# A change to a kernel

A Trainium2 kernel in raw Bass. Each change is traced through the code before it is run; then its result is given, and at the end why.

## The inputs

From the reference program:

~~~python
kernel_name = 'mk_macaron_d1_jaxref_r8_4b6b0a'
~~~

The reference program's inputs, by name, type and shape:

~~~text
L0_attn_x: float32 [1, 2048, 256]
L0_attn_w_project: float32 [768, 256]
L0_attn_w_out: float32 [256, 256]
L0_ffn_gate_W_packed: int32 [2048, 128]
L0_ffn_gate_scales: float32 [2048, 8]
L0_ffn_up_W_packed: int32 [2048, 128]
L0_ffn_up_scales: float32 [2048, 8]
L0_ffn_down_W_packed: int32 [256, 1024]
L0_ffn_down_scales: float32 [256, 64]
~~~

## The kernel

This version passes the check below. Parts that the changes do not touch are left out, as marked.

~~~python
import concourse.bass as bass
from concourse import mybir
from contextlib import ExitStack
def macaron_block(nc, x, w_project, w_out, gate_packed, gate_scales, up_packed, up_scales,
                  down_packed, down_scales, out):
    f32, f16, i32 = mybir.dt.float32, mybir.dt.float16, mybir.dt.int32
    ALU, ACT, AX = mybir.AluOpType, mybir.ActivationFunctionType, mybir.AxisListType
    P = 128
    T, D = x.shape[1], x.shape[2]
    F = gate_packed.shape[0]
    BLK = D // gate_scales.shape[1]
    HEADS, HD = 16, D // 16
    TT = T // P
    CT = 512
    NCH = T // CT
    TPC = CT // P
    NT = F // P
    KT = D // P
    NJ = NT // 2
    EPS = 1e-5
    GH = 4
    NG = HEADS // GH
    NPAIR = HEADS // 2
    BIG = 30000.0
    MSCALE = 256.0
    MSCALE_PAIR = 0x5C005C00
    EXP_SCALE = float(HD) ** -0.5
    X_POW, W_POW, P_POW, V_POW = 11, 12, 14, 6
    I_POW = -8
    FP4_POW = 14
    ctx = ExitStack()
    with ctx:
        def sb(name, shape, dt):
            return ctx.enter_context(nc.sbuf_tensor(name, shape, dt))
        def sem(name):
            return ctx.enter_context(nc.semaphore(name))
        xres = sb("xres", [P, TT * D], f32)
        xT = [sb(f"xT{k}", [P, 2, KT, CT], f16) for k in range(2)]
        wg = sb("wg", [P, 2, KT, F], f16)
        wu = sb("wu", [P, 2, KT, F], f16)
        wd = sb("wd", [P, NT, 2 * D], f16)
        wp = sb("wp", [P, 2, KT, 3 * D], f16)
        wo = sb("wo", [P, KT, 2 * D], f16)
        v1 = sb("v1", [P, TT, HEADS, HD + 1], f32)
        ident = sb("ident", [P, P], f32)
        big_id = sb("big_id", [P, P // 2], f16)
        tri_a = sb("tri_a", [P, 2, P], f16)
        tri_b = sb("tri_b", [P, 2, P], f16)
        sg = sb("sg", [P, NT, D // BLK], f32)
        su = sb("su", [P, NT, D // BLK], f32)
        sd = sb("sd", [P, KT, F // BLK], f32)
        amax = sb("amax", [P, 5], f32)
        amax_top = sb("amax_top", [P, 1], f32)
# ... lines 54 to 71 left out
        recip = su[:, 4:8, :].rearrange("p a b -> p (a b)").rearrange("p (r k) -> p r k", r=2)
        m_split = sb("m_split", [P, 2, 2, 2, 8], f16)
        m_rows = sd[0:32, :, :].rearrange("r k b -> r (k b)").bitcast(f16).rearrange("r (g q) -> r g q", g=2)
        ident16 = sb("ident16", [P, P], f16)
        oT = sb("oT", [P, NG, CT], f32)
        qreg = [sb(f"qreg{k}", [P, NPAIR, CT], f16) for k in range(2)]
        kreg = sb("kreg", [P, NPAIR, T], f16)
        inter = sb("inter", [P, 2, NT, CT], f16)
        wreg = sb("wreg", [P, 8, CT], f32)
        p_ring = inter[:, :, :, :].rearrange("p s n t -> p (s n t)").bitcast(f32)\
            .rearrange("p (k a q) -> p k a q", k=8, a=2)
        att = inter[:, 1, 14:16, :].rearrange("p n t -> p (n t)").bitcast(f32).rearrange("p (r d) -> p r d", r=2)
        attT = inter[:, 0, 14:16, :].rearrange("p n t -> p (n t)")\
            .rearrange("p (r s k q) -> p r s k q", r=2, s=2, k=KT)
        kflat = kreg[:, :, :].rearrange("p a t -> p (a t)").bitcast(i32)
        gate_nat, up_nat, down_nat = (kflat[:, k * 2048:(k + 1) * 2048] for k in range(3))
        proj_nat = kflat[:, 6144:6144 + 1536].bitcast(f32)
        out_nat = kflat[:, 7680:8192].bitcast(f32)
        code_pair = [[oT[:, 2 * k + m, :].bitcast(i32) for m in range(2)] for k in range(2)]
        v_flat = v1[:, :, :, :].rearrange("p a h e -> p (a h e)")
        vals = [v_flat[:, 1024 * k:1024 * (k + 1)] for k in range(4)]
        gelu_ring = wreg[:, 0:3, :]
        prod_ring = wreg[:, 3:6, :]
        yn = wreg[:, 6:8, :].rearrange("p a b -> p (a b)").rearrange("p (n d) -> p n d", d=D)
        qk_flat = oT[:, :, :].bitcast(f16).rearrange("p a b -> p (a b)").rearrange("p (s m t) -> p s m t", s=2, m=4)
        qk_dram = nc.dram_tensor("qk_split", [2, 4, P, T], f16, kind="Internal").ap()
        ps = ctx.enter_context(nc.psum_tensor("ps", [P, 8 * 512], f32))
        def bank(b, n=512, at=0):
            return ps[:, 512 * b + at:512 * b + at + n]
        s_scales, s_down_in = sem("scales_in"), sem("down_packed_in")
        s_packed = [[sem(f"{m}_packed_in{q}") for q in range(4)] for m in ("gate", "up")]
        s_proj_in, s_out_in = sem("proj_in"), sem("w_out_in")
        s_x = [sem(f"x_in{k}") for k in range(NCH)]
        s_x_back = sem("x_in0_back")
        s_yn_first, s_xt_first, s_xh_first = sem("first_normalised"), sem("first_half_transposed"), sem("first_half_high")
        s_const = sem("constants")
        s_pool = sem("pool_step")
        s_dve = sem("dve_step")
        s_amax, s_amax_rows = sem("amax"), sem("amax_in_rows")
        s_amax_diag, s_amax_all = sem("amax_on_diagonal"), sem("amax_on_all_partitions")
# ... lines 112 to 131 left out
        block = ctx.enter_context(nc.Block())
        NPIECE = 4
# ... lines 134 to 136 left out
        W_BANKS = 3
        GROUP_AT = (0, 0, 1, 1, 3, 4, 6, 6, 11, 12, 13, 13, 16, 18, 18, 21, 22, 24, 26, 26, 28, 29, 29, 31, 31, 31)
        DECODE_AT = (0, 0, 1, 3, 6, 10, 13, 14, 20, 23)
        OTHER_AT = {10: ("statistics", 0), 12: ("statistics", 1), 14: ("statistics", 2), 16: ("statistics", 3),
# ... lines 141 to 156 left out
        NGRP = NG * NCH
        MAIN = [("ffn", 1), ("ffn", 2), ("attention", 0), ("ffn", 3), ("attention", 1), ("ffn", 4), ("attention", 2),
                ("ffn", 5), ("attention", 3), ("ffn", 6), ("ffn", 7)]
        JOBS = [(0, "x"), (1, "x"), (0, "ffn"), (2, "x"), (1, "ffn"), (3, "x"), (2, "ffn"), (0, "attention"),
                (3, "ffn"), (1, "attention"), (2, "attention"), (3, "attention")]
        INPUT_JOB = [0, 1, 3, 5, 7, 9, 10, 11]
        SLOTTED = ("max", "rows", "o", "split", "project", "transpose", "qk", "v")
        def max_units(c, g):
            return [(TPC * c + q, hp, CT * part, min(CT, P * (TPC * c + q + 1) - CT * part), part)
                    for q in range(TPC) for part in range(c + 1) for hp in range(2)]
        def the_order():
            order = []
            pe, act, dve, pool = 0.0, 0.0, 0.0, 0.0
            mode, solo, turn, ring = None, True, 0, 0
            bank_end, end = [0.0] * 8, {("transpose", 1): 0.0}
            gelu_end, prod_end, inter_end, exp_end = {}, {}, {}, []
            pv_next, pv_in_bank = 0, 0.0
            LAG = 0.35
            FFN_UNITS = 36
# ... lines 176 to 180 left out
            COST = {"rows": (0.1, 0.35), "o": (0.25, 1.0), "split": (0.3, 1.15), "project": (0.8, 1.2),
                    "transpose": (1.0, 1.25), "qk": (2.6, 1.3), "v": (2.6, 1.25)}
            def run(kind, cost, ready=0.0):
                nonlocal pe, mode
                pe = max(pe, ready) + (0.1 if kind != mode else 0.0) + cost
                mode = kind
            def banks_of(kind):
                if solo:
                    return ((4, 5), (6, 7))[turn]
                return tuple(5 + (ring + k) % 3 for k in range(2 if kind == "max" else 1))
            def cost_of(item):
                kind, n, u = item
                return 0.03 + u[3] / 2400 + 0.07 * (u[4] == n // NG) if kind == "max" else COST[kind][0]
            def start_of(item):
                kind, n, u = item
                if kind in ("negate", "statistics"):
                    return 0.0
                ready = {"max": ("stacks", n // NG), "rows": ("negate", n), "o": ("copy", NG * (n // TPC) + NG - 1),
                         "split": ("o", n), "project": ("split", n), "transpose": ("normal", n)}.get(kind)
                if kind in ("qk", "v"):
                    ready = ("transpose", 2 + 2 * n)
                return max([end.get(ready, 1e9)] + [bank_end[b] for b in banks_of(kind)])
# ... lines 203 to 239 left out
            def fill_ffn():
                done = 0
                while done < 2:
                    for queue in (chain, project_in, todo):
                        if queue and start_of(queue[-1]) <= pe + 0.05 and (queue[-1][0] != "max" or dve <= pe + 2.0):
                            done += queue[-1][0] not in ("negate", "statistics", "rows")
                            put(queue.pop())
                            break
                    else:
                        return
            def ffn(cc):
                nonlocal pe, act, dve, pool, solo, turn
                solo, turn = True, 0
                bank_end[4] = max(bank_end[4], pv_in_bank)
                act += 1.3
                job = INPUT_JOB[cc + 1] if cc + 1 < 2 * NCH else None
                asked = job is None
                if cc <= NCH:
                    project_in[:] = [("v", cc - 1, None), ("qk", cc - 1, 1), ("qk", cc - 1, 0), ("transpose", 2 * cc, None),
                                     ("statistics", 2 * cc, None)]
                for n in range(NT):
                    for kind in ("gate", "up"):
                        b = n % 2 + (0 if kind == "gate" else 2)
                        ready = (gelu_end if kind == "gate" else prod_end).get((cc, n - 2), bank_end[b])
                        run("full", 1.3, max(ready, end["transpose", INPUT_JOB[cc]]))
                        order.append((kind, cc, n, None))
                        if kind == "gate":
                            act = gelu_end[cc, n] = max(act, pe + LAG, inter_end.get((cc, n - 3), 0.0)) + 0.69
# ... lines 268 to 276 left out
                    if not asked and n >= 6 and not chain and len(project_in) < 4:
                        put(("statistics", job, None))
                        asked = True
                while project_in:
                    put(project_in.pop())
                act = max(act, prod_end[cc, NT - 1]) + 0.62
                pool = inter_end[cc, NT - 1] = max(pool, act) + 1.15
                if job is not None:
                    if not asked:
                        put(("statistics", job, None))
                    put(("transpose", job, None))
                for m in range(TPC):
                    for k in range(4):
                        ready = inter_end[cc, 4 * k + 3] if m == 0 else 0.0
                        run("full", 1.3, max(ready, gelu_end[cc, 14 + m] if m < 2 else prod_end[cc, 12 + m]))
                        order.append(("down", cc, (m, k), None))
                        if k == 3:
                            dve = bank_end[m] = max(dve, pe + LAG) + 1.0
                        fill_ffn()
            def pv():
                nonlocal pe, act, pv_next, pv_in_bank
                n, c, g, j = steps[pv_next]
                w, last = CT - max(0, P * (j - TPC * c)), j == TPC * (c + 1) - 1
                ready = max(exp_end[2 * pv_next + 1], max(pv_in_bank, bank_end[4]) if j == 0 else 0.0)
                run("columns", 0.03 + 4 * w / 2400, ready)
                order.append(("pv", pv_next, last, None))
                if last:
                    act = end["copy", n] = pv_in_bank = max(act, pe + LAG) + 0.62
                pv_next += 1
            def pace(now, place_now):
# ... lines 307 to 310 left out
                for n in range(now + 1, NGRP):
# ... lines 312 to 316 left out
                    due = max(due, rest / max(1, pairs + guests))
                return due
            def fill_attention(until, credit):
                while todo:
                    item = todo[-1]
                    start, late = start_of(item), 0.9 if credit >= 1 else 0.0
                    if item[0] == "negate" or start <= pe + max(0.05, late) and \
                            max(start, pe) + cost_of(item) <= until + late:
                        credit -= item[0] == "max"
                        put(todo.pop())
                    else:
                        break
                return credit
            def attention(c):
                nonlocal pe, act, solo, ring
# ... lines 332 to 334 left out
                for n in range(NG * c, NG * c + NG):
# ... lines 336 to 339 left out
                    for t in range(first_step[n], last_step):
                        j = steps[t][3]
                        w = CT - max(0, P * (j - TPC * c))
                        for hp in range(2):
# ... lines 344 to 346 left out
                            exp_end.append(act)
                            order.append(("scores", t, hp, None))
                            if hp == 1 and pv_next < t:
                                pv()
                            credit = fill_attention(bank_end[2 - b], credit + pace(n, (t, hp)))
                while pv_next < last_step:
                    pv()
                for kind, q in (("o", 0), ("o", 1), ("split", 0), ("o", 2), ("split", 1), ("project", 0), ("o", 3),
                                ("split", 2), ("project", 1), ("split", 3), ("project", 2), ("project", 3)):
                    chain.append((kind, TPC * c + q, None))
                chain.reverse()
            for kind, k in MAIN:
                (ffn if kind == "ffn" else attention)(k)
            return order
        order = the_order()
        slots = [(kind, n, u, at) for kind, n, u, at in order if kind in SLOTTED]
        written = {(kind, n): k + 1 for k, (kind, n, _, _) in enumerate(slots) if kind != "max"}
        def in_two(kind, at):
            return kind == "max" and at not in ((4, 5), (6, 7))
        freed_at, place, reads, latest = [], {}, 0, {}
        for kind, n, u, at in slots:
            freed_at.append(max(latest.get(b, 0) for b in at))
            for k, b in enumerate(at):
                latest[b] = reads + (k + 1 if in_two(kind, at) else 1)
            reads += 2 if in_two(kind, at) else 1
            if kind != "max":
                place[kind, n] = reads
        before, seen = [], {"pairs": 0, "groups": 0, "downs": TPC, "slots": 0, "low": 0, "projected": 0}
        for kind, n, u, at in order:
            before.append(dict(seen))
            if kind == "scores":
                seen["pairs"] += 1
            elif kind == "pv" and u:
                seen["groups"] += 1
            elif kind == "down" and u[1] == 3:
                seen["downs"] += 1
            elif kind in SLOTTED:
                seen["slots"] += 1
                if 4 in at:
                    seen["low"] = sum(2 if in_two(x[0], x[3]) else 1 for x in slots[:seen["slots"]])
                if kind == "project":
                    seen["projected"] = seen["slots"]
        def load_packed(queue, m, q):
            dst, src = ((gate_nat, gate_packed), (up_nat, up_packed))[m]
            queue.dma_start(dst[:, 512 * q:512 * q + 512],
                            src.rearrange("(q p r) c -> q p (r c)", p=P, r=TPC)[q]).then_inc(s_packed[m][q], 16)
        def load_scales(queue, dst, src):
            queue.dma_start(dst[:, :, :].rearrange("p (q r) b -> p q (r b)", r=TPC),
                            src.rearrange("(q p r) b -> p q (r b)", p=P, r=TPC)).then_inc(s_scales, 16)
        def load_x(queue, c, tiles, landed):
            queue.dma_start(xres[:, TPC * D * c + D * tiles.start:TPC * D * c + D * tiles.stop]
                            .rearrange("p (n d) -> p n d", d=D),
                            x[0, CT * c + P * tiles.start:CT * c + P * tiles.stop, :]
                            .rearrange("(n p) d -> p n d", p=P)).then_inc(landed, 16)
        ones_row = half_sum[0:3, 0, 0:P]
        @block.sync
        def _(sp):
            load_scales(sp, sg, gate_scales)
            load_packed(sp, 0, 0)
            load_x(sp, 0, slice(2, TPC), s_x_back)
            for q in range(1, NPIECE):
                load_packed(sp, 0, q)
            sp.dma_start(down_nat.rearrange("p (k c) -> p k c", k=KT),
                         down_packed.rearrange("(k p) c -> p k c", p=P)).then_inc(s_down_in, 16)
            sp.dma_start(proj_nat.rearrange("p (m d) -> p m d", d=D),
                         w_project.rearrange("(m p) d -> p m d", p=P)).then_inc(s_proj_in, 16)
            sp.dma_start(out_nat.rearrange("p (m d) -> p m d", d=D),
                         w_out.rearrange("(m p) d -> p m d", p=P)).then_inc(s_out_in, 16)
            for k in range(1, NCH):
                load_x(sp, k, slice(0, TPC), s_x[k])
            def stack_source(c, m0, half, part):
                return qk_dram[part, m0:m0 + 2, :, CT * c:CT * (c + 1)]\
                    .rearrange("m (p a d) t -> a d (m p) t", a=2, d=HD)[half]
            def spread(c):
                cols = slice(CT * c, CT * (c + 1))
                sp.wait_ge(s_slot_read, place["qk", c])
                sp.dma_start(qk_dram[:, :, :, cols].rearrange("s m p t -> p s m t"), qk_flat).then_inc(s_qk_out, 16)
                if c == 0:
                    sp.wait_ge(s_ones, 6)
                sp.wait_ge(s_qk_out, 16 * (c + 1))
                for half in range(2):
                    for row in range(3):
                        r = 64 * half + HD * row
                        sp.dma_start(kreg[r:r + HD, :, cols],
                                     stack_source(c, 2, half, (0, 0, 1)[row])).then_inc(s_kstack[c], 16)
                if c >= 2:
                    sp.wait_ge(s_score, 2 * first_step[NG * (c - 1)])
                for half in range(2):
                    for row in range(3):
                        r = 64 * half + HD * row
                        sp.dma_start(qreg[c % 2][r:r + HD, :, :],
                                     stack_source(c, 0, half, (0, 1, 0)[row])).then_inc(s_qstack[c], 16)
            def load_maxima(n):
                c, g = n // NG, n % NG
                sp.wait_ge(s_slot_read, place["rows", n])
                for a in range(2):
                    r = 64 * a + 3 * HD
                    dst = qreg[c % 2][r:r + 2, 2 * g:2 * g + 2, :].rearrange("r a t -> r (a t)")
                    sp.dma_start(dst.rearrange("r (k q) -> r k q", q=P),
                                 m_rows[16 * a:16 * a + 16, n % 2, :]).then_inc(s_mdma[n % 2], 16)
            def store(c):
                sp.wait_ge(s_resid, 1 + TPC * (NCH + c + 1))
                sp.dma_start(out[0, CT * c:CT * (c + 1), :].rearrange("(n p) d -> p n d", p=P),
                             xres[:, TPC * D * c:TPC * D * (c + 1)].rearrange("p (n d) -> p n d", d=D))\
                  .then_inc(s_store, 16)
            for kind, n, u, at in order:
                if kind == "v":
                    spread(n)
                elif kind == "rows":
                    load_maxima(n)
                elif kind == "down" and n >= NCH and u == (TPC - 1, 3):
                    store(n - NCH)
            sp.wait_ge(s_store, 16 * NCH)
        def normalise(pool, own, job, chunk):
            pool.wait_ge(s_stats, job + 1)
            own(pool.tensor_scalar(neg_mean[:, :], mv[:, :, 0], -1.0, None, ALU.mult))
            own(pool.tensor_scalar(rstd[:, :], mv[:, :, 1], EPS, 2.0 ** (-2 * X_POW), ALU.add, ALU.mult))
            own(pool.tensor_tensor(rstd[:, :], rstd[:, :], minus_half[:, :], ALU.pow))
            if not job:
                pool.sem_inc(s_rstd, 1)
                return
            if job < 3:
                pool.wait_ge(s_xt, job)
            else:
                pool.wait_ge(s_slot, written["transpose", job - 1])
            for n in range(TPC):
                last = pool.tensor_scalar(yn[:, n, :], xres[:, D * (TPC * chunk + n):D * (TPC * chunk + n + 1)],
                                          neg_mean[:, n:n + 1], rstd[:, n:n + 1], ALU.add, ALU.mult)
            last.then_inc(s_yn, 1)
        @block.gpsimd
        def _(pool):
            step = [0]
            def own(ins):
                ins.then_inc(s_pool, 1)
                step[0] += 1
                pool.wait_ge(s_pool, step[0])
            own(pool.memset(ones_row, 1.0))
            own(pool.memset(ident[:, :], 0.0))
            pool.affine_select(out=ident[:, :], in_=ident[:, :], compare_op=ALU.not_equal, fill=1.0,
                               base=0, pattern=[[-1, P]], channel_multiplier=1).then_inc(s_const, 1)
            own(pool.memset(minus_half[:, :], -0.5))
            own(pool.memset(ident16[:, :], 0.0))
            own(pool.affine_select(out=ident16[:, :], in_=ident16[:, :], compare_op=ALU.not_equal, fill=1.0,
                                   base=0, pattern=[[-1, P]], channel_multiplier=1))
            pool.wait_ge(s_scales, 48)
            def decoded(n):
                m, q = pieces[n]
                pool.wait_ge(s_code, n + 1)
                if n >= 4:
                    pool.wait_ge(s_wt, 2 * (n - 4) + 2)
                rows = 4 if m < 2 else KT
                codes = [c.bitcast(f16).rearrange("p (r j two) -> p r j two", r=rows, two=2)[:, :, :, 1]
                         for c in code_pair[n % 2]]
                scales = (sg[:, 4 * q:4 * q + 4, :], su[:, 4 * q:4 * q + 4, :], sd[:, :, 16 * q:16 * q + 16])[m]
                for k in range(2):
                    dst = vals[n % 4].rearrange("p (r k j) -> p r k j", r=rows, k=2)[:, :, k, :]\
                        .rearrange("p r (b e) -> p r b e", e=BLK // 2)
                    last = pool.tensor_tensor(
                        dst, codes[k].rearrange("p r (b e) -> p r b e", e=BLK // 2),
                        scales.unsqueeze(3).to_broadcast(list(dst.shape)), ALU.mult)
                last.then_inc(s_vals, 1)
            decoded(0)
            normalise(pool, own, 0, 0)
            decoded(1)
            for kind, n in first:
                if kind == "decode":
                    decoded(n)
                elif kind == "up":
                    pool.wait_ge(s_ihigh, n + 1)
                    pool.tensor_tensor(inter[:, 1, n, :], prod_ring[:, n % 3, :], inter[:, 0, n, :],
                                       ALU.subtract).then_inc(s_inter, 1)
                elif kind == "normalise":
                    normalise(pool, own, n, JOBS[n][0])
            pool.wait_ge(s_wt, len(groups))
            H = P // 2
            v_half, k_quarter = TT * HEADS * (HD + 1) // 2, NPAIR * T // 2 // 4
            def constants(k):
                if k < 2:
                    pool.memset(v_flat[:, v_half * k:v_half * k + v_half], 1.0).then_inc(s_ones, 1)
                elif k < 6:
                    pool.memset(kflat[:, k_quarter * (k - 2):k_quarter * (k - 1)], MSCALE_PAIR).then_inc(s_ones, 1)
                    if k == 5:
                        pool.memset(tri_a[:, :, :], -BIG)
                        pool.memset(tri_b[:, :, :], -BIG)
                        own(pool.memset(big_id[:, :], 0.0))
                elif k < 8:
                    a = k - 6
# ... lines 534 to 537 left out
                    for u in range(2):
                        pool.affine_select(out=tri_a[rows, u, :], in_=tri_a[rows, u, :], compare_op=ALU.is_gt, fill=0.0,
                                           base=H * u, pattern=[[-1, P]], channel_multiplier=1)
                        last = pool.affine_select(out=tri_b[rows, u, :], in_=tri_b[rows, u, :], compare_op=ALU.is_gt,
                                                  fill=0.0, base=-H * u, pattern=[[1, P]], channel_multiplier=-1)
                    last.then_inc(s_const, 1)
                    pool.wait_ge(s_const, 2 + a)
            for (kind, n, u, at), had in zip(order, before):
                if kind == "statistics":
                    normalise(pool, own, n, JOBS[n][0])
                elif kind == "up":
                    k = n * NT + u
# ... lines 550 to 556 left out
        def w_bank(k):
            return bank(4 + k % W_BANKS)
        def group_banks(k):
            kind, j = groups[k]
            src = w_bank(k).rearrange("p (k n) -> p k n", k=KT)
            if kind in ("gate", "up", "proj"):
                w = {"gate": wg, "up": wu, "proj": wp}[kind]
                return src, [w[:, s, :, 256 * j:256 * j + 256] for s in range(2)]
            w, a = (wd, 2 * j) if kind == "down" else (wo, 0)
            return src, [w[:, a:a + 2, D * s:D * s + D] for s in range(2)]
        MATRIX = ("gate", "up", "down", "proj", "out")
        def factor(k):
            m = MATRIX.index(groups[k][0])
            return mul_w[:, m:m + 1]
        def down_bank(n):
            return bank(n)
        HALF = CT // 2
        XT_BANKS = [bank(6 + h).rearrange("p (k t) -> p k t", k=KT) for h in range(2)]
        def copy_o(act, n, t):
            c, g = n // NG, n % NG
            if g == 0:
                act.wait_ge(s_qk_out, 16 * min(c + 2, NCH))
                if c:
                    act.wait_ge(s_slot, written["o", TPC * c - 1])
            act.wait_ge(s_pv, t)
            act.activation(oT[:, g, :], bank(4), ACT.Copy).then_inc(s_o, 1)
        @block.scalar
        def _(act):
# ... lines 585 to 587 left out
            for q in range(NPIECE):
                load_packed(act, 1, q)
            act.wait_ge(s_const, 1)
            act.activation(gelu_ring[:, 2, 0:1], ident[:, 0:1], ACT.Gelu_apprx_tanh)
            act.sem_inc(s_gelu, 1)
            def weights_high(k):
                src, (high, _) = group_banks(k)
                act.wait_ge(s_wt, k + 1)
                act.wait_ge(s_scaled, 1 if groups[k][0] in MATRIX[:3] else 2)
                act.activation(high, src, ACT.Copy, scale=factor(k)).then_inc(s_wh, 1)
            def x_high_half(half):
                act.activation(xT[0][:, 0, :, HALF * half:HALF * half + HALF], XT_BANKS[half], ACT.Copy)\
                   .then_inc(s_xh if half else s_xh_first, 1)
            def first_chunk():
                for kind, n in first:
                    if kind == "gate":
# ... lines 604 to 607 left out
                        if n >= 2:
                            high(0, n - 2)
                    elif kind == "weights":
                        weights_high(n)
                high(0, NT - 2)
                high(0, NT - 1)
                act.wait_ge(s_xt, 2)
                x_high_half(0)
                x_high_half(1)
            def high(cc, n, projected=0):
                k = cc * NT + n
                act.wait_ge(s_prod, k + 2)
                if n == 0:
                    act.wait_ge(s_down_done, 1 + TPC * cc)
                if n == NT - 2 and projected:
                    act.wait_ge(s_slot, projected)
                act.activation(inter[:, 0, n, :], prod_ring[:, n % 3, :], ACT.Copy).then_inc(s_ihigh, 1)
# ... lines 625 to 632 left out
            for (kind, n, u, at), had in zip(order, before):
# ... lines 634 to 647 left out
                elif kind == "gate":
# ... lines 649 to 653 left out
                    if u:
                        high(n, u - 1, had["projected"])
                elif kind == "up" and u == NT - 1:
                    high(n, u, had["projected"])
                elif kind == "transpose":
                    act.wait_ge(s_slot, slot + 1)
                    act.activation(xT[JOBS[n][1] == "ffn"][:, 0, :, :],
                                   ps[:, 512 * at[0]:512 * at[0] + 1024].rearrange("p (k t) -> p k t", k=KT),
                                   ACT.Copy).then_inc(s_xh, 1)
                elif kind == "qk":
                    if n and u == 0:
                        act.wait_ge(s_qk_out, 16 * n)
                        if n >= 2:
                            act.wait_ge(s_slot, written["o", TPC * (n - 2) + TPC - 1])
                    act.wait_ge(s_slot, slot + 1)
                    act.activation(qk_flat[:, 0, 2 * u:2 * u + 2, :],
                                   ps[:, 512 * at[0]:512 * at[0] + 1024].rearrange("p (m t) -> p m t", m=2),
                                   ACT.Copy, scale=s_qk[:, 0:1]).then_inc(s_qkh, 1)
                slot += kind in SLOTTED
        @block.vector
        def _(dve):
            step = [0]
            def own(ins):
                ins.then_inc(s_dve, 1)
                step[0] += 1
                dve.wait_ge(s_dve, step[0])
            dve.sem_inc(s_prod, 1)
            dve.sem_inc(s_resid, 1)
            dve.wait_ge(s_scales, 48)
            for k, s in enumerate((sg, su, sd)):
                last = dve.tensor_reduce(amax[:, k:k + 1], s[:, :, :].rearrange("p a b -> p (a b)"), AX.X,
                                         ALU.max, apply_absolute_value=True)
            last.then_inc(s_amax, 1)
            def statistics(chunk, n):
                dve.bn_stats(stats[:, n, :], xres[:, bass.ds(chunk * (TPC * D) + n * D, D)]).then_inc(s_dve, 1)
            def aggregate():
                for n in range(TPC):
                    last = dve.bn_aggr(mv[:, n, :], stats[:, n, :])
                last.then_inc(s_stats, 1)
            def weights_low(k):
                src, (high, low) = group_banks(k)
                dve.wait_ge(s_wh, k + 1)
                dve.scalar_tensor_tensor(out=low, in0=src, scalar=factor(k), in1=high, op0=ALU.mult,
                                         op1=ALU.subtract).then_inc(s_wl, 1)
            def decode(n):
                m, q = pieces[n]
                if m < 2:
                    dve.wait_ge(s_packed[m][q], 16)
                elif q == 0:
                    dve.wait_ge(s_down_in, 16)
                nat = (gate_nat, up_nat, down_nat)[m]
                if m < 2:
                    w = nat[:, 512 * q:512 * q + 512]
                else:
                    w = nat.rearrange("p (k c) -> p k c", k=KT)[:, :, 256 * q:256 * q + 256]
                def like(t):
                    return t if m < 2 else t.rearrange("p (k c) -> p k c", k=KT)
                if n >= 2:
                    dve.wait_ge(s_vals, n - 1)
                for k in range(2):
                    dve.tensor_scalar(like(code_pair[n % 2][k]), w, 28 - 4 * k, 3, ALU.logical_shift_left,
                                      ALU.arith_shift_right).then_inc(s_dve, 1)
                for k in range(2):
                    step[0] += 1
                    dve.wait_ge(s_dve, step[0])
                    c = code_pair[n % 2][k]
                    last = dve.tensor_scalar(c, c, -0x72000000, None, ALU.bitwise_and)
                last.then_inc(s_code, 1)
            def amax_on_diagonal(turn, count):
                dve.wait_ge(s_amax_rows, turn)
                own(dve.tensor_reduce(amax_top[0:count, :], bank(7, P)[0:count, :], AX.X, ALU.max))
                dve.tensor_tensor(amax_diag[0:count, 0:count], ident[0:count, 0:count],
                                  amax_top[0:count, 0:1].to_broadcast([count, count]), ALU.mult)\
                   .then_inc(s_amax_diag, 1)
            def powers(turn, cols, power):
                dve.wait_ge(s_amax_all, turn)
                r, i = pow_r[:, cols], pow_i[:, cols]
                own(dve.tensor_scalar(r, bank(7, cols.stop - cols.start, P), 2.0 ** -60, None, ALU.max))
                own(dve.tensor_scalar(r.bitcast(i32), r.bitcast(i32), 0x7F800000, None, ALU.bitwise_and))
                own(dve.tensor_scalar(i.bitcast(i32), r.bitcast(i32), -1.0, float(254 << 23), ALU.mult, ALU.add))
                own(dve.tensor_scalar(mul_w[:, cols], i, 2.0 ** power, None, ALU.mult))
            decode(0)
            dve.wait_ge(s_const, 1)
            amax_on_diagonal(1, 3)
            dve.wait_ge(s_x[0], 16)
            for n in range(TPC):
                if n == 2:
                    dve.wait_ge(s_x_back, 16)
                statistics(0, n)
            step[0] += TPC
            dve.wait_ge(s_dve, step[0])
            aggregate()
            powers(1, slice(0, 3), W_POW + FP4_POW)
            dve.sem_inc(s_scaled, 1)
            dve.wait_ge(s_rstd, 1)
            for n in range(TPC):
                dve.tensor_scalar(yn[:, n, :], xres[:, D * n:D * n + D], neg_mean[:, n:n + 1],
                                  rstd[:, n:n + 1], ALU.add, ALU.mult).then_inc(s_yn_first if n < TPC - 1 else s_yn, 1)
            dve.tensor_scalar(kappa[:, :], pow_i[:, 0:1], 2.0 ** (I_POW - X_POW - W_POW), None, ALU.mult)
            dve.tensor_scalar(gelu_in[:, :], pow_r[:, 0:1], 2.0 ** (-X_POW - W_POW), None, ALU.mult)
            def x_low_half(half):
                t = slice(HALF * half, HALF * half + HALF)
                last = dve.tensor_tensor(xT[0][:, 1, :, t], XT_BANKS[half], xT[0][:, 0, :, t], ALU.subtract)
                if half:
                    last.then_inc(s_xl, 1)
            weights_low(0)
            dve.wait_ge(s_xh_first, 1)
            x_low_half(0)
            dve.wait_ge(s_xh, 1)
            x_low_half(1)
            decode(1)
            weights_low(1)
            own(dve.tensor_scalar(tmp1[:, :], pow_r[:, 0:1], pow_r[:, 1:2], 0.5 * 2.0 ** (-I_POW - W_POW),
                                  ALU.mult, ALU.mult))
            own(dve.tensor_scalar(s_down[:, :], tmp1[:, :], pow_r[:, 2:3], None, ALU.mult))
            def projections_amax():
                dve.wait_ge(s_proj_in, 16)
                dve.tensor_reduce(amax[:, 3:4], proj_nat, AX.X, ALU.max, apply_absolute_value=True)
                dve.wait_ge(s_out_in, 16)
                dve.tensor_reduce(amax[:, 4:5], out_nat, AX.X, ALU.max,
                                  apply_absolute_value=True).then_inc(s_amax, 1)
            def projections_powers():
                powers(2, slice(3, 5), P_POW)
                dve.tensor_scalar(s_qk[:, :], pow_r[:, 3:4], 2.0 ** (-X_POW - P_POW), None, ALU.mult)
                dve.tensor_scalar(s_out[:, :], pow_r[:, 3:4], pow_r[:, 4:5], 2.0 ** (-V_POW - P_POW),
                                  ALU.mult, ALU.mult).then_inc(s_scaled, 1)
            def product(cc, n):
                k = cc * NT + n
                if n >= 3:
                    dve.wait_ge(s_inter, k - 2)
                dve.wait_ge(s_up, k + 1)
                dve.wait_ge(s_gelu, k + 2)
                dve.scalar_tensor_tensor(out=prod_ring[:, n % 3, :], in0=bank(2 + n % 2), scalar=kappa[:, 0:1],
                                         in1=gelu_ring[:, n % 3, :], op0=ALU.mult, op1=ALU.mult).then_inc(s_prod, 1)
            def residual(cc, n):
                k, row = cc * TPC + n, D * (TPC * (cc % NCH) + n)
                dve.wait_ge(s_down_done, k + 2)
                dst = xres[:, row:row + D]
                dve.scalar_tensor_tensor(out=half_sum[:, n % 2, :], in0=down_bank(n)[:, D:2 * D],
                                         scalar=s_down[:, 0:1], in1=dst, op0=ALU.mult, op1=ALU.add).then_inc(s_half, 1)
                dve.wait_ge(s_half, k + 1)
                dve.scalar_tensor_tensor(out=dst, in0=down_bank(n)[:, 0:D], scalar=s_down[:, 0:1],
                                         in1=half_sum[:, n % 2, :], op0=ALU.mult, op1=ALU.add).then_inc(s_resid, 1)
            def first_chunk():
                for kind, n in first:
# ... lines 799 to 804 left out
                    elif kind == "statistics":
# ... lines 806 to 808 left out
                        statistics(1, n)
                        step[0] += 1
                        if n == TPC - 1:
                            dve.wait_ge(s_dve, step[0])
                            aggregate()
                    elif kind == "widest":
# ... lines 815 to 830 left out
            def maxima(kind, n, unit, at, had):
                c, r = n // NG, n % 2
                if kind == "statistics":
# ... lines 834 to 839 left out
                    for k in range(TPC):
                        statistics(chunk, k)
                    step[0] += TPC
                    dve.wait_ge(s_dve, step[0])
                    aggregate()
                    return
                if kind == "negate":
                    dve.wait_ge(s_slot_read, read[0])
                    m = m_part[:, r, 0, :]
                    if c:
                        m = m_all[:, r, :]
                        own(dve.tensor_reduce(m, m_part[:, r, 0:c + 1, :].rearrange("p j k -> p k j"), AX.X, ALU.max))
                    m = m.rearrange("p (a k) -> p a k", a=2)
                    own(dve.tensor_scalar(m_split[:, r, :, 0, :], m, -1.0 / MSCALE, None, ALU.mult))
                    dve.scalar_tensor_tensor(out=m_split[:, r, :, 1, :], in0=m, scalar=-1.0 / MSCALE,
                                             in1=m_split[:, r, :, 0, :], op0=ALU.mult,
                                             op1=ALU.subtract).then_inc(s_mneg, 1)
                    return
                dve.wait_ge(s_slot, slot[0] + 1)
                if at[-1] == at[0] + 1:
                    both = ps[:, 512 * at[0]:512 * at[0] + 1024].rearrange("p (a n) -> p a n", a=2)
                if kind == "o":
                    o = bank(at[0]).rearrange("p (h e) -> p h e", e=32)
                    own(dve.reciprocal(recip[:, r, :], o[:, :, HD]))
                    dve.tensor_tensor(att[:, r, :].rearrange("p (h e) -> p h e", e=HD), o[:, :, 0:HD],
                                      recip[:, r, :].unsqueeze(2).to_broadcast([P, HEADS, HD]), ALU.mult)\
                       .then_inc(s_slot_read, 1)
                elif kind == "split":
                    src = bank(at[0], D).rearrange("p (k t) -> p k t", k=KT)
                    own(dve.tensor_copy(attT[:, r, 0, :, :], src))
                    dve.tensor_tensor(attT[:, r, 1, :, :], src, attT[:, r, 0, :, :], ALU.subtract)\
                       .then_inc(s_slot_read, 1)
                elif kind == "project":
                    dst = xres[:, D * n:D * n + D]
                    dve.wait_ge(s_resid, 1 + had["downs"])
                    own(dve.scalar_tensor_tensor(out=half_sum[:, r, :], in0=bank(at[0], D, D), scalar=s_out[:, 0:1],
                                                 in1=dst, op0=ALU.mult, op1=ALU.add))
                    dve.scalar_tensor_tensor(out=dst, in0=bank(at[0], D), scalar=s_out[:, 0:1],
                                             in1=half_sum[:, r, :], op0=ALU.mult,
                                             op1=ALU.add).then_inc(s_slot_read, 1)
# ... lines 880 to 890 left out
                elif kind == "v":
# ... lines 892 to 894 left out
                    dve.tensor_scalar(heads, ps[:, 512 * at[0]:512 * at[0] + 1024].rearrange("p (k e) -> p k e", e=HD),
                                      2.0 ** (V_POW - X_POW - P_POW), None, ALU.mult).then_inc(s_slot_read, 1)
                elif kind == "rows":
                    if n >= 2:
                        dve.wait_ge(s_mdma[r], 16 * 2 * (n // 2))
                    dve.tensor_copy(m_rows[:, r, :], ps[0:32, 512 * at[0]:512 * at[0] + P // 2].bitcast(f16))\
                       .then_inc(s_slot_read, 1)
                else:
# ... lines 903 to 921 left out
        def _(pe):
            pe.sem_inc(s_down_done, 1)
            pe.wait_ge(s_const, 1)
            def transpose_weights(k):
                kind, j = groups[k]
# ... lines 927 to 953 left out
            def transpose_x(n):
                v = yn[:, n, :].rearrange("p (j k) -> p j k", k=KT)
                for kt in range(KT):
                    last = pe.transpose(XT_BANKS[n // 2][:, kt, P * (n % 2):P * (n % 2) + P], v[:, :, kt], ident[:, :])
                return last
            def three_passes(dst, w, cols, buf=0):
                for kt in range(KT):
                    pe.matmul(dst, w[:, 0, kt, cols], xT[buf][:, 0, kt, :], start=(kt == 0), stop=False)
                    pe.matmul(dst, w[:, 0, kt, cols], xT[buf][:, 1, kt, :], start=False, stop=False)
                    last = pe.matmul(dst, w[:, 1, kt, cols], xT[buf][:, 0, kt, :], start=False, stop=(kt == KT - 1))
                return last
            def gate(cc, n):
                k = cc * NT + n
                if n >= 2:
                    pe.wait_ge(s_gelu, k)
                elif cc:
                    pe.wait_ge(s_resid, 1 + TPC * (cc - 1) + n + 1)
                three_passes(bank(n % 2), wg, slice(P * n, P * n + P)).then_inc(s_gate, 1)
            def up(cc, n):
                k = cc * NT + n
                if n >= 2:
                    pe.wait_ge(s_prod, k)
                elif cc:
                    pe.wait_ge(s_resid, 1 + TPC * (cc - 1) + n + 3)
                three_passes(bank(2 + n % 2), wu, slice(P * n, P * n + P)).then_inc(s_up, 1)
# ... lines 979 to 1016 left out
            def amax_rows(turn, cols):
                pe.wait_ge(s_amax, turn)
                pe.transpose(bank(7, P)[0:cols.stop - cols.start, :], amax[:, cols], ident[:, :]).then_inc(s_amax_rows, 1)
            def amax_everywhere(turn, count):
                pe.wait_ge(s_amax_diag, turn)
                pe.matmul(bank(7, count, P), ones_row[0:count, :], amax_diag[0:count, 0:count], start=True, stop=True)\
                  .then_inc(s_amax_all, 1)
# ... lines 1024 to 1040 left out
            def planned(kind, n, unit, at, had):
# ... lines 1042 to 1084 left out
                else:
                    i, hp, k0, w, part = unit
                    if g == 0 and unit[0:3] == (TPC * c, 0, 0):
                        pe.wait_ge(s_kstack[c], 16 * 6)
                        pe.wait_ge(s_qstack[c], 16 * 6)
                        if c == 0:
                            pe.wait_ge(s_const, 3)
                    pair = 2 * g + hp
                    q0, diag = P * (i - TPC * c), P * i - k0
# ... lines 1094 to 1100 left out
                slot[0] += 1
            def masked(dst, tri):
                for u in range(2):
                    for a in range(2):
                        rows = slice(64 * a, 64 * a + 64)
                        last = pe.matmul(dst[a][:, 64 * u:64 * u + 64], tri[rows, u, :], big_id[rows, :],
                                         start=False, stop=u == 1)
                return last
# ... lines 1109 to 1125 left out
            def weighted_values(t, had):
                n, c, g, j = steps[t]
                q0 = max(0, P * (j - TPC * c))
                if j == 0:
                    if n:
                        pe.wait_ge(s_o, n)
                    pe.wait_ge(s_slot_read, had["low"])
                    pe.wait_ge(s_slot_read, place["v", c])
                for h in range(GH):
# ... lines 1135 to 1157 left out
_INS = ["L0_attn_x", "L0_attn_w_project", "L0_attn_w_out", "L0_ffn_gate_W_packed", "L0_ffn_gate_scales",
        "L0_ffn_up_W_packed", "L0_ffn_up_scales", "L0_ffn_down_W_packed", "L0_ffn_down_scales"]
def kernel(**inputs):
# ... lines 1161 to 1166 left out
    for name in _INS:
        a = _np.ascontiguousarray(inputs[name])
        arrays[f"in_{name}"] = a
        args.append(nc.dram_tensor(f"in_{name}", a.shape, _mybir.dt.from_np(a.dtype), kind="ExternalInput").ap())
    shape = inputs["L0_attn_x"].shape
    args.append(nc.dram_tensor("out_x", shape, _mybir.dt.float32, kind="ExternalOutput").ap())
# ... lines 1173 to 1176 left out
~~~

## The check

Each version is built for the chip and then run in the instruction-level simulator with its race detector on. The run must end, and the outputs must be finite and agree with the reference within bounds. A version can fail by a data race, a semaphore race, a deadlock, NaN or inf, wrong values, a read of memory that it has not written, or a refusal by the build. The simulator fills memory that was never written with NaN and refuses most reads of bytes that still belong to an earlier tile.

## Change 1, to the kernel above

~~~diff
--- before.py
+++ after.py
@@ -3,7 +3,7 @@
 from contextlib import ExitStack
 def macaron_block(nc, x, w_project, w_out, gate_packed, gate_scales, up_packed, up_scales,
                   down_packed, down_scales, out):
-    f32, f16, i32 = mybir.dt.float32, mybir.dt.float16, mybir.dt.int32
+    f32, f16, i32, u8 = mybir.dt.float32, mybir.dt.float16, mybir.dt.int32, mybir.dt.uint8
     ALU, ACT, AX = mybir.AluOpType, mybir.ActivationFunctionType, mybir.AxisListType
     P = 128
     T, D = x.shape[1], x.shape[2]
@@ -388,8 +388,9 @@
                     seen["projected"] = seen["slots"]
         def load_packed(queue, m, q):
             dst, src = ((gate_nat, gate_packed), (up_nat, up_packed))[m]
-            queue.dma_start(dst[:, 512 * q:512 * q + 512],
-                            src.rearrange("(q p r) c -> q p (r c)", p=P, r=TPC)[q]).then_inc(s_packed[m][q], 16)
+            queue.dma_start(dst[:, 512 * q:512 * q + 512].bitcast(u8)[:, 3:2048],
+                            src.rearrange("(q p r) c -> q p (r c)", p=P, r=TPC)[q].bitcast(u8)[:, 0:2045])\
+                 .then_inc(s_packed[m][q], 16)
         def load_scales(queue, dst, src):
             queue.dma_start(dst[:, :, :].rearrange("p (q r) b -> p q (r b)", r=TPC),
                             src.rearrange("(q p r) b -> p q (r b)", p=P, r=TPC)).then_inc(s_scales, 16)
@@ -406,8 +407,9 @@
             load_x(sp, 0, slice(2, TPC), s_x_back)
             for q in range(1, NPIECE):
                 load_packed(sp, 0, q)
-            sp.dma_start(down_nat.rearrange("p (k c) -> p k c", k=KT),
-                         down_packed.rearrange("(k p) c -> p k c", p=P)).then_inc(s_down_in, 16)
+            sp.dma_start(down_nat.rearrange("p (k c) -> p k c", k=KT).bitcast(u8)[:, :, 3:4096],
+                         down_packed.rearrange("(k p) c -> p k c", p=P).bitcast(u8)[:, :, 0:4093])\
+              .then_inc(s_down_in, 16)
             sp.dma_start(proj_nat.rearrange("p (m d) -> p m d", d=D),
                          w_project.rearrange("(m p) d -> p m d", p=P)).then_inc(s_proj_in, 16)
             sp.dma_start(out_nat.rearrange("p (m d) -> p m d", d=D),
@@ -480,6 +482,8 @@
                 ins.then_inc(s_pool, 1)
                 step[0] += 1
                 pool.wait_ge(s_pool, step[0])
+            own(pool.memset(kflat[:, 0:4096].bitcast(u8).rearrange("p (k b) -> p k b", b=2048)[:, :, 0:3], 0))
+            own(pool.memset(down_nat.bitcast(u8).rearrange("p (k b) -> p k b", k=KT)[:, :, 0:3], 0))
             own(pool.memset(ones_row, 1.0))
             own(pool.memset(ident[:, :], 0.0))
             pool.affine_select(out=ident[:, :], in_=ident[:, :], compare_op=ALU.not_equal, fill=1.0,
@@ -710,14 +714,12 @@
                     return t if m < 2 else t.rearrange("p (k c) -> p k c", k=KT)
                 if n >= 2:
                     dve.wait_ge(s_vals, n - 1)
-                for k in range(2):
-                    dve.tensor_scalar(like(code_pair[n % 2][k]), w, 28 - 4 * k, 3, ALU.logical_shift_left,
-                                      ALU.arith_shift_right).then_inc(s_dve, 1)
-                for k in range(2):
-                    step[0] += 1
-                    dve.wait_ge(s_dve, step[0])
-                    c = code_pair[n % 2][k]
-                    last = dve.tensor_scalar(c, c, -0x72000000, None, ALU.bitwise_and)
+                low, high = code_pair[n % 2]
+                own(dve.tensor_scalar(like(low), w, 4, 3, ALU.logical_shift_left, ALU.arith_shift_right))
+                dve.tensor_scalar(low, low, -0x72000000, None, ALU.bitwise_and).then_inc(s_dve, 1)
+                last = dve.tensor_scalar(like(high), w, 3, -0x72000000, ALU.arith_shift_right, ALU.bitwise_and)
+                step[0] += 1
+                dve.wait_ge(s_dve, step[0])
                 last.then_inc(s_code, 1)
             def amax_on_diagonal(turn, count):
                 dve.wait_ge(s_amax_rows, turn)
@@ -732,8 +734,8 @@
                 own(dve.tensor_scalar(r.bitcast(i32), r.bitcast(i32), 0x7F800000, None, ALU.bitwise_and))
                 own(dve.tensor_scalar(i.bitcast(i32), r.bitcast(i32), -1.0, float(254 << 23), ALU.mult, ALU.add))
                 own(dve.tensor_scalar(mul_w[:, cols], i, 2.0 ** power, None, ALU.mult))
+            dve.wait_ge(s_const, 1)
             decode(0)
-            dve.wait_ge(s_const, 1)
             amax_on_diagonal(1, 3)
             dve.wait_ge(s_x[0], 16)
             for n in range(TPC):
~~~

### Trace

1. The hunks in order.
 - The dtype line adds `u8`.
 - `load_packed` now moves bytes: destination bytes 3..2047 of each 512-word chunk of `gate_nat`/`up_nat`, source bytes 0..2044. `s_packed[m][q]` still gets 16.
 - The `down_packed` load moves source bytes 0..4092 into bytes 3..4095 of each of the KT rows, with `s_down_in`.
 - Pool gains two `own(pool.memset(...))` over the first 3 bytes of every gate, up and down chunk, ahead of `ones_row`.
 - `decode` changes from two shifts plus two ANDs to shift and AND for `low` and one fused op for `high`. It touches `code_pair`, `s_dve`, `s_code`.
 - `dve.wait_ge(s_const, 1)` moves ahead of `decode(0)`.

2. Shapes. `HEADS, HD = 16, D // 16`, and the row offsets `64 * half + HD * row` fit HD=16, so D=256 and KT=2. `kflat[:, k * 2048:...]` gives 2048 words per matrix. A gate chunk is 512 words = 2048 bytes per partition, with (r c) = 4·128 words. A down row is 1024 words = 4096 bytes, two rows. Destination 3:2048 has 2045 elements and source 0:2045 has 2045. For down, 3:4096 and 0:4093 both have 4093. The shapes agree, both sides are u8, so the HWDGE queues need no cast. One-byte operands may start at any address, as the Trainium skill states under operand start alignment. Each row is one contiguous run, so descriptor counts stay near 128 and 256 over the engines.

3. What does a destination word hold? Word i is bytes 4i..4i+3. Byte 4i+3 comes from source byte 4i, the lowest byte of word i. Bytes 4i..4i+2 come from source 4i-3..4i-1, the upper bytes of word i-1, or the memset zeros for i=0. So word i = code_i·2^24 plus something below bit 24. Word 0 gets byte 3 = source 0. Middle word 256 gets byte 1027 = source 1024. Last word 511 gets byte 2047 = source 2044. For down, the last word 1023 gets byte 4095 = source 4092. No code is cut off: the three dropped bytes are upper bytes of the last word.

4. Does the new arithmetic give the old codes? Old low: `w << 28`, arithmetic right 3, AND with -0x72000000 = 0x8E000000 (bit 31 and bits 27..25). New low: `w, 4, 3` makes (code·2^24)<<4 = code<<28, then right 3, then the same AND. Old high: `w << 24`, right 3, AND. New high: w is already code·2^24, right 3, AND. Example code 0xB5: new low 0x50000000>>3 = 0x0A000000, masked 0x0A000000. High 0xB5000000>>3 = 0xF6A00000, masked 0x86000000. The old route gives the same pair. Bits under 24 could leak: for low they reach at most bit 27 after the left shift, then bit 24; for high at most bit 20. Both lie under the mask's bit 25. Values are identical even if the neighbouring bytes are not zero.

5. Is the fused `high` op legal? `ALU.arith_shift_right, ALU.bitwise_and` are both bit operations on i32 with i32 output. In raw-bit mode an immediate is a raw 32-bit pattern, as the Trainium skill says, so 3 and -0x72000000 are taken exactly. The negative pattern was an immediate in the removed AND too, there as the first scalar. `like(high)` and `w` have matching 3-D shapes for down, and flat ones for gate and up.

6. Are all bytes written before the first read? `kflat[:, 0:4096].bitcast(u8)` is 16384 bytes, split with b=2048 into 8 chunks: four gate, four up. `[:, :, 0:3]` fills 0,2048,...,14336 plus 0..2. `down_nat` is 8192 bytes, k=2, b=4096, bytes 0..2 and 4096..4098. With the DMA bytes 3 onward every byte has a writer.

7. Who orders the memsets before DVE's read? Both are inside `own`, which waits `s_pool` 1 and then 2. Then `ones_row` and `ident` take 3 and 4, and the `affine_select` increments `s_const` by 1. DVE now waits `s_const` 1 before `decode(0)`. The chain is memset complete → Pool wait → affine_select → `s_const` → DVE read. For later pieces, DVE's later position carries it. ACT's load of up and SP's loads are covered by `s_packed` and `s_down_in`. The old wait before `amax_on_diagonal` is still ahead of it.

8. Do the memsets race with the loads? Nothing orders Pool's memset against the DMA, so it rests on disjoint bytes: 0..2 against 3..2047, and per 4096 for down. Would interleaved strided ranges be confused for overlapping? `x_high_half(1)` writes columns 256..511 of each kt while DVE's `x_low_half(0)`, after `s_xh_first` only, reads columns 0..255 of each kt. Those are interleaved and unordered, and the starting version passes, so strided patterns are resolved exactly. That precedent does not show byte granularity within a word, so a small doubt stays. On the machine, rows of 2045 and 4093 bytes are above the 512-byte read-modify-write size.

9. Semaphores of `decode`. Old: two increments of `s_dve`, two of `step`. New: `own` one, low AND one, matched by `step[0] += 1`. Totals equal, so later `s_dve` targets hold. First trip: own waits 1, the AND raises to 2, the wait for 2 follows `high`. Low's shift result is completed by `own` before the in-place AND reads it. `high` reads only `w` and writes a different buffer, so it needs no wait on low.

10. Does `s_code` cover low's AND as well? `last.then_inc(s_code, 1)` attaches to `high`, issued after the AND. VectorE is strict FIFO, so `high` completing comes after the AND. The DVE `wait_ge` lies between creating `last` and attaching the increment; the increment belongs to that instruction object, not to the wait. Pool's `wait_ge(s_code, n + 1)` thus sees both codes. Reuse of `code_pair` at n+2 is still held by `s_vals` n+1.

11. Deadlock by the moved wait? Pool reaches `s_const` with no wait on DVE, before `s_scales`. DVE's `s_amax` increment precedes the moved wait. No cycle. Pool's later `kflat` memsets follow `s_wt` as before. Part of the `constants` lines are left out; they carry no change.

12. Weighing. The values are equal, all bytes have writers, and counts match. The riskiest new access is DVE's read of the memset bytes in `decode(0)`; `dve.wait_ge(s_const, 1)` ahead of it closes that. Remaining doubts are the u8 bitcast of DRAM patterns in the builder and byte granularity of the detector. A pass is expected.

Verdict before the run: it passes the check (chance of passing: 84 in 100).

### Result

The version failed with a data race.

~~~text
RaceCondition: Single-core race (core 0)
WRITE(kreg) without proper synchronization with prior op WRITE(kreg) which is Pool instruction #5, but this WRITE is only synchronized with Pool instructions through #4. The current op is SDMA packets on HWDGE queue of SP (qSPDynamicHW) engines 0,1,2,3,4,5,6,7,8,9,10,11,12,13,14,15 (#1 on engine 0).
The two writes touch different bytes of one aligned 4-byte SBUF block, which the hardware read-modify-writes as a unit.
Prior Instruction I-186 :  PL Memset out=[dt.uint8@kreg_set:[[32768, 128], [2048, 8], [1, 3]]] mode=Const constant=0  update:S[pool_step]++1
Current Instruction I-53 :  SP DMACopy out=[dt.uint8@kreg_set+3:[[32768, 128], [1, 2045]]] in=[dt.uint8@in_L0_ffn_gate_W_packed_set:[[2048, 128], [1, 2045]]] queue=qSPDynamicHW mode=Copy oob_is_err=True cce_op=AluOpType.bypass single_packet=False ant_dge_precooked=True  update:S[gate_packed_in0]+=16
~~~

## Trying a fix

The message sets Pool's `Memset` I-186, `[2048, 8], [1, 3]` at `kreg`, Pool instruction #5, against SP's load I-53, `kreg_set+3`, 2045 bytes, synchronised with Pool only through #4. The memset writes bytes 0..2 of each gate and up chunk and the load starts at byte 3, so both touch bytes 0..3, one aligned word written by read-modify-write. Disjoint bytes are thus not enough, and neither queue waits for Pool. The change's `[:, 3:2048]` together with the new memset set this off. ACT's up loads and the down load at `3:4096` have the same slip. A repair can complete both memsets, `s_pool` 1 and 2, before any shifted load. A wait in `load_packed` serves SP and ACT, and SP's down load follows it. Dropping the memsets would leave unwritten bytes for `decode`.

~~~diff
--- before.py
+++ after.py
@@ -389,4 +389,5 @@
         def load_packed(queue, m, q):
             dst, src = ((gate_nat, gate_packed), (up_nat, up_packed))[m]
+            queue.wait_ge(s_pool, 2)
             queue.dma_start(dst[:, 512 * q:512 * q + 512].bitcast(u8)[:, 3:2048],
                             src.rearrange("(q p r) c -> q p (r c)", p=P, r=TPC)[q].bitcast(u8)[:, 0:2045])\
~~~

Each shifted load now starts after both memsets have completed, so the shared first words are ordered, for down too. Pool reaches `s_pool` 2 without waiting on anybody, so no cycle arises. Its later increments follow waits on the counted ones, so they do not race with this wait. Chunk ends are word-aligned and add no further sharing. What remains is a fault hidden behind the first, most likely in the fused `high` op, which the failing run may not have reached. Chance of passing: 89 in 100.

The patched version passed the check.

The pass confirms that waiting for both memsets before the shifted loads clears the race and exposes no second fault; no chip ran it. It cures the fault and keeps the byte shift. Given up is the overlap of both memsets with the packed loads and SP's loads queued behind them; gate and up need only `s_pool` 1. "neither queue waits for Pool" is too wide: SP later has `sp.wait_ge(s_ones, 6)`, and ACT's left-out lines before its loads make that half a guess.

## Why change 1 failed

The deciding rule comes from the message: the hardware read-modify-writes an aligned 4-byte block as a unit. Before the change the packed loads wrote whole words, and no early memset touched them. By that statement a chip could lose the code byte of a chunk's word 0, or the zeros; lost zeros are harmless, because the mask drops them. No chip was run.

The trace in hindsight. Step 8 found that "Nothing orders Pool's memset against the DMA", then rested on disjoint bytes, as if separate bytes were separate memory.

Its precedent shows nothing about two writers inside one 4-byte block. In `x_high_half`/`x_low_half` the boundary is f16 column 256, byte 512, so no aligned 4-byte block is shared. The step admitted that gap but still closed with a small doubt. Its 512-byte remark concerns transfer size, not the edge word. The printed offset 3, with no wait in `load_packed`, showed the shared block before the run.

Step 7 holds for DVE's read: `s_packed` and `s_down_in` order loads before DVE, but they do not order memsets before loads. Step 12 then called that read the riskiest new access, although the unordered pair of writes from step 8 was the one that failed.

The patched version leaves the `decode` increments and the arithmetic of steps 4 and 5 as they were, and it passed.

To carry over. When a change gives different bytes of SBUF to an engine write and a DMA write that are unordered, as Pool's memset and SP's load here, divide the byte offsets at their edges by 4 and drop the remainder: if both writers have a byte in the same aligned 4-byte block, they need an order even though no byte is common.
